# A change to a kernel

A Trainium2 kernel in raw Bass. Each change is traced through the code before it is run; then its result is given, and at the end why.

## The inputs

From the reference program:

~~~python
kernel_name = 'mk_vit_tower_postln_d2_tok_img768_r4_5e2490'
~~~

The reference program's inputs, by name, type and shape:

~~~text
x: float32 [16, 3, 96, 96]
L0_tok_conv_w: float32 [192, 3, 16, 16]
L0_tok_conv_b: float32 [192]
L0_tok_pos_table: float32 [1024, 192]
L0_attn_w_qkv: float32 [192, 576]
L0_attn_b_qkv: float32 [576]
L0_attn_w_proj: float32 [192, 192]
L0_attn_b_proj: float32 [192]
L0_ffn_ln1_g: float32 [192]
L0_ffn_ln1_b: float32 [192]
L0_ffn_in_w: float32 [576, 192]
L0_ffn_in_b: float32 [576]
L0_ffn_out_w: float32 [192, 192]
L0_ffn_out_b: float32 [192]
L0_ffn_mlp_w1: float32 [192, 768]
L0_ffn_mlp_b1: float32 [768]
L0_ffn_mlp_w2: float32 [768, 192]
L0_ffn_mlp_b2: float32 [192]
L0_ffn_ln2_g: float32 [192]
L0_ffn_ln2_b: float32 [192]
L0_ffn_gate_w: float32 [4, 192]
L0_ffn_gate_b: float32 [4]
L0_ffn_exp_w1: float32 [4, 192, 768]
L0_ffn_exp_b1: float32 [4, 768]
L0_ffn_exp_w2: float32 [4, 768, 192]
L0_ffn_exp_b2: float32 [4, 192]
L1_attn_Wq: float32 [192, 192]
L1_attn_bq: float32 [192]
L1_attn_Wk: float32 [192, 192]
L1_attn_bk: float32 [192]
L1_attn_Wv: float32 [192, 192]
L1_attn_bv: float32 [192]
L1_ffn_gumbel_weights: float32 [3]
L1_ffn_n1l_g: float32 [192]
L1_ffn_n1l_b: float32 [192]
L1_ffn_n1s_g: float32 [192]
L1_ffn_n1s_b: float32 [192]
L1_ffn_w_qkv: float32 [192, 576]
L1_ffn_w_proj: float32 [192, 192]
L1_ffn_b_proj: float32 [192]
L1_ffn_n2l_g: float32 [192]
L1_ffn_n2l_b: float32 [192]
L1_ffn_n2s_g: float32 [192]
L1_ffn_n2s_b: float32 [192]
L1_ffn_w_fc1: float32 [192, 768]
L1_ffn_b_fc1: float32 [768]
L1_ffn_w_fc2: float32 [768, 192]
L1_ffn_b_fc2: float32 [192]
~~~

## The kernel

This version passes the check below. Parts that the changes do not touch are left out, as marked.

~~~python
import numpy as np
import concourse.bass as bass
from concourse import mybir
from contextlib import ExitStack
F32 = mybir.dt.float32
F32R = mybir.dt.float32r
ALU = mybir.AluOpType
ACT = mybir.ActivationFunctionType
AX = mybir.AxisListType
IMAGES, IN_CH, SIDE_PX, PATCH = 16, 3, 96, 16
GRID = SIDE_PX // PATCH
SEQ = GRID * GRID
TOKENS = IMAGES * SEQ
DIM, HEADS, HIDDEN, EXPERTS = 192, 12, 768, 4
HEAD = DIM // HEADS
PATCH_K = IN_CH * PATCH * PATCH // 128
HALF = DIM // 2
REST = DIM - 128
TILE = 96
TILES = TOKENS // TILE
BLOCK = TOKENS // 2
BTILES = TILES // 2
HK = HIDDEN // 128
PAIRS = IMAGES // 2
BPAIRS = PAIRS // 2
PAIR = 2 * SEQ
SECOND = 64
ROWS = SECOND + SEQ
GROUP = 3
GROUPS = HEADS // GROUP
GK = GROUP * SEQ
GV = GROUP * HEAD
GW = GV + GROUP
STRIP = 32
STRIPS = HALF // STRIP
SHEADS = STRIP // HEAD
SCOLS = 2 * SHEADS * SEQ
TURNED_BANK = STRIPS
EPS = 1e-5
WARM = 4
BANK = 512
SLOT = 256
KEEP = (DIM, DIM // 2, DIM // 3)
COLS = ["A0_bq", "A0_bk0", "A0_bk1", "A0_bv", "A1_bq", "A1_bk0", "A1_bk1", "A1_bv", "A2_bq", "A2_bk"]
GCOLS = ["ln1_g", "ln1_b", "ln2_g", "ln2_b", "n1l_g", "n1l_b", "n1s_g", "n1s_b", "n2l_g", "n2l_b", "n2s_g", "n2s_b"]
HCOLS = ["M", "E0", "E1", "E2", "E3", "F"]
BROWS = ["conv_b", "A0_bp", "A1_bp", "mlp_b2", "A2_bv", "A3_bp", "fc2_b"]
GATE_AT = len(BROWS) * DIM
GUM_AT = GATE_AT + EXPERTS
NROWS = GUM_AT + 3
ID_AT = 0
HM_AT = ID_AT + 128
VM_AT = HM_AT + SHEADS
AM_AT = VM_AT + GROUPS * GW
GT_AT = AM_AT + PAIR
GE_AT = GT_AT + EXPERTS * EXPERTS
NCONST = GE_AT + EXPERTS * EXPERTS
MHA = {0: 0, 1: 1, 3: 2}
ROUNDS = ["M", "E0", "E1", "E2", "E3", "F"]
X_OF = {0: 0, 1: 1, 2: 4, 3: 5}
NORM_OF = {0: "a", 2: "c", 3: "n2"}
NORM_BEHIND = {("M", 0): "ln2", ("M", 1): "ln2", ("E3", 0): "b", ("E3", 1): "b", ("F", 0): "d", ("V2", 1): "d"}
def _front(a, b):
    return [("x", X_OF[a], b), ("k", a, b), ("q", a, b), ("vt", a, b)]
def _attend(a, b, before, norm, split, then):
    s, e, t, w = [[(n, a, b, i) for i in range(BPAIRS)] for n in "SETW"]
    v = [("v", a, b, j) for j in range(2)]
    out = [] if not before else [("z2", before[1])] if before[0] == 2 else [("O", *before)]
    o = [s[0]] + out + [e[0], s[1], e[1]] + ([("p", *before)] if before else [])
    if then[-1][0] == "h" and then[0] == ("x", 2, 0):
        return o + [t[0], then[0], s[2], v[0], e[2], w[0], s[3], v[1], e[3], t[1], then[2], w[1], t[2]] + split + [
            then[3], w[2], t[3], w[3]]
    o += [t[0], s[2], v[0], e[2]] + norm + [w[0], s[3]]
    if then[-1][0] == "h":
        return o + [then[0], e[3], t[1], v[1], w[1], t[2]] + split + [then[2], w[2], t[3], ("table", "gelu"), w[3], then[3]]
    return o + [then[0], e[3], t[1], v[1], w[1]] + _residual_norm(norm) + [then[1], t[2], then[2], w[2]] + split + [then[3], t[3], w[3]]
def _joined(first, second):
    return first[:-1] + [second[0], first[-1]] + second[1:]
def _residual_norm(norm):
    return [("nh",) + n[1:] for n in norm if n[1] in ("a", "c")]
def _hidden(rnd, b):
    return [("h", rnd, b, i) for i in range(HK // 2)]
# ... lines 83 to 128 left out
ORDER = _order()
SPLIT_X = [p[1:] for p in ORDER if p[0] == "x" and p[1] != X_OF[2]]
BOTH_X = [x for x in SPLIT_X if x[0] in (1, 3, 5, 6)]
SPLIT_A = [p[1] for p in ORDER if p[0] == "qs"]
def _vector_order():
    o = list(ORDER)
    def move(piece, behind):
        o.remove(piece)
        o.insert(o.index(behind) + 1, piece)
# ... lines 138 to 155 left out
def _scalar_order():
    o = list(ORDER)
    for i in (1, 0):
        o.remove(("h", "M", 0, i))
        o.insert(o.index(("T", 1, 1, 3)) + 1, ("h", "M", 0, i))
    o.remove(("h", "F", 0, 0))
    o.insert(o.index(("table", "gelu")) + 1, ("h", "F", 0, 0))
    o.insert(o.index(("T", 1, 1, 2)) + 1, ("table", "gelu"))
    return o
VECTOR_ORDER = _vector_order()
SCALAR_ORDER = _scalar_order()
IDLE = {
# ... lines 168 to 185 left out
GAINS = {1: (("ln1_g", "ln1_b"),) * 2, 3: (("ln2_g", "ln2_b"),) * 2,
         5: (("n1l_g", "n1l_b"), ("n1s_g", "n1s_b")), 6: (("n2l_g", "n2l_b"), ("n2s_g", "n2s_b"))}
TURNS = [p for p in ORDER if _emptying(p) is not None]
TURN = {p: i for i, p in enumerate(TURNS)}
EMPTIED = {}
# ... lines 191 to 194 left out
def _numbered(kind):
    return {p: i for i, p in enumerate([p for p in ORDER if p[0] == kind])}
HIDDEN_NO, SECOND_NO, SPLIT_NO, VALUES_NO = _numbered("h"), _numbered("s"), _numbered("ws"), _numbered("v")
NORMS = {"a": 2, "ln2": 1, "b": 1, "c": 2, "n2": 1, "d": 1}
LAST_NORM = ("d", 1)
NORM_NO, NORMED_FIRST, NORMED = {}, {}, {}
# ... lines 201 to 207 left out
WIDTH = {"V1": KEEP[1], "V2": KEEP[2]}
SECOND_BANKS = {s: 2 * s[2] for s in SECOND_NO}
SECOND_BANKS["s", "V1", 1] = 0
RESIDUAL_AT = {("vt", 0, 0): ("A0", 0), ("c", 1): ("A0", 1)}
# ... lines 212 to 218 left out
RESIDUAL_NO = {RESIDUAL_AT[p]: i for i, p in enumerate([p for p in ORDER if p in RESIDUAL_AT])}
def tower(nc, x, conv_w, pos, qkv0, proj0, inw, outw, mw1, mw2, ew1, ew2, eb2, gw, qkv2, proj2, qkv3, proj3,
          fw1, fw2, cols, gcols, hcols, brows, const, out):
    ctx = ExitStack()
    with ctx:
        def sb(name, shape, dt=F32):
            return ctx.enter_context(nc.sbuf_tensor(name, shape, dt))
        def sem(name):
            return ctx.enter_context(nc.semaphore(name))
# ... lines 228 to 241 left out
        const_sb = sb("const_sb", [128, NCONST])
# ... lines 243 to 253 left out
        KB = sb("KB", [HALF, 2, IMAGES, SHEADS, SEQ])
        H = sb("H", [TILE, TILES, DIM])
        RB = sb("RB", [TILE, TILES, DIM])
        Y = sb("Y", [TILE, TILES, DIM])
        NRM = sb("NRM", [TILE, TILES, DIM])
        XT = sb("XT", [128, 2, TOKENS])
        XH = sb("XT_hi", [128, 2, TOKENS], F32R)
        XL = sb("XT_lo", [128, TOKENS], F32R)
        VT3 = sb("VT3", [HALF, 2, IMAGES // 2, GROUP * SEQ])
        QT = sb("QT", [HALF, 2, TOKENS])
        KT = sb("KT", [HALF, 2, TOKENS])
        OT = KT
# ... lines 266 to 268 left out
        V = values[0:GK, :].rearrange("p (i g w) -> p i g w", i=IMAGES, g=GROUPS)
# ... lines 270 to 276 left out
        XP = values[0:PAIR, 0:PAIRS * DIM].rearrange("p (t c) -> p t c", t=PAIRS)
        P = sb("P", [ROWS, 2, HEADS, SEQ])
        PT = sb("PT", [GK, 2, GROUPS, ROWS])
        O = sb("O", [ROWS, BPAIRS, DIM])
# ... lines 281 to 291 left out
        L = sb("L", [TILE, TILES, EXPERTS])
        LX = sb("LX", [TILE, TILES, EXPERTS])
        LE = sb("LE", [TILE, TILES, EXPERTS])
# ... lines 295 to 299 left out
        G = [ctx.enter_context(nc.psum_tensor(f"G{i}", [128, 2, BANK], F32)) for i in range(2)]
        R = ctx.enter_context(nc.psum_tensor("R", [128, 4, BANK], F32))
        R_slots = R[:, :, :].rearrange("p b n -> p (b n)")
        h_dram = nc.dram_tensor("h_scratch", [TOKENS, DIM], F32).ap()
        def gslots(turn, parts, n):
            g = G[TURN[turn] % 2][0:parts, :, :].rearrange("p b n -> p (b n)")
            return g.rearrange("p (s c) -> p s c", c=SLOT)[:, 0:n, 0:DIM]
        def gbanks(turn, parts, n):
            return G[TURN[turn] % 2][0:parts, :, 0:n]
        def bt(b):
            return slice(b * BTILES, (b + 1) * BTILES)
        def bc(b):
            return slice(b * BLOCK, (b + 1) * BLOCK)
        def col(name, half):
            return cols_sb[:, COLS.index(name), half:half + 1]
        def gcol(name, k):
            return gcols_sb[:, GCOLS.index(name), k:k + 1]
        def row(name, parts, n):
            i = BROWS.index(name)
            return brows_sb[0:parts, i * DIM:(i + 1) * DIM].unsqueeze(1).broadcast_to([parts, n, DIM])
        LOADS = [f"x{t}" for t in range(BTILES + 1)] + ["conv_w0", "conv_w1", "conv_b", "pos0", "pos1", "ident", "brows", "const", "cols", "gcols", "qkv0", "qkv1", "qkv2",
                 "qkv3", "proj0", "proj1", "proj2", "proj3", "hcols", "gw", "eb2"]
        loaded = {n: sem("loaded_" + n) for n in LOADS}
        raw_loaded = [sem("raw_w1_loaded"), sem("raw_w2_loaded")]
        full = sem("turn_full")
# ... lines 325 to 328 left out
        kb_act = sem("keys_spread_act")
# ... lines 330 to 361 left out
        def wait_full(eng, turn):
            eng.wait_ge(full, TURN[turn] + 1)
        def wait_keys(eng, a, b):
            eng.wait_ge(kb_act, 2 * (2 * MHA[a] + b + 1))
            eng.wait_ge(kb_dve, 2 * (2 * MHA[a] + b + 1))
        def key_spread(a, b, half, j):
            g = gbanks(("k", a, b), HALF, BLOCK)[:, half, :].rearrange("p (i m) -> p i m", m=SEQ)
            return KB[:, half, b * IMAGES // 2:(b + 1) * IMAGES // 2, j, :], g, const_sb[0:HALF, HM_AT + j:HM_AT + j + 1]
# ... lines 370 to 382 left out
        def pair_no(a, b, t):
            return (2 * MHA[a] + b) * BPAIRS + t
        def wait_hid_free(eng, rnd, b):
            n = HIDDEN_NO["h", rnd, b, 0]
            before = [h for h in list(HIDDEN_NO)[:n] if HID_AT[h[1], h[2]] == HID_AT[rnd, b]]
            if before:
                eng.wait_ge(rfull, BTILES * (SECOND_NO["s", before[-1][1], before[-1][2]] + 1))
        def wait_slot_free(eng, r, i):
            if r >= 2 and i == 0:
                wait_full(eng, ("h", ROUNDS[r - 2], 1, HK // 2 - 1))
            elif r >= 2:
                eng.wait_ge(rfull, BTILES * (SECOND_NO["s", ROUNDS[r - 2], 1] + 1))
# ... lines 395 to 397 left out
            def load(name, dst, src):
                sp.dma_start(dst, src).then_inc(loaded[name], 16)
            def load_raw(i, src):
                if i >= 2:
                    sp.wait_ge(ws_hi, i - 1)
                    sp.wait_ge(ws_lo, i - 1)
                sp.dma_start(raw[i % 2][:], src).then_inc(raw_loaded[i % 2], 16)
# ... lines 405 to 446 left out
            def idle(piece, bank):
                for i in range(IDLE.get(piece, 0)):
                    mm(bank[:, 0:128], ident, ident, start=True, stop=True)
            def claim(turn):
                if TURN[turn] >= 2:
                    wait_emptied(pe, TURNS[TURN[turn] - 2])
                idle(turn, G[TURN[turn] % 2][:, 0, :])
            def mm_split(o, w, m, start, stop):
                mm(o, w[0], m[0], start=start, stop=False)
                mm(o, w[0], m[1], start=False, stop=False)
                return mm(o, w[1], m[0], start=False, stop=stop)
            def mm_stacked(o, w, columns, tokens):
                wide, rest = [p[:, 0, columns] for p in w], [p[:, 1, columns] for p in w]
                mm(o, wide[0], XH[:, 0, tokens], start=True, stop=False)
                mm(o, wide[0], XL[:, tokens], start=False, stop=False)
                mm(o, wide[1], XH[:, 0, tokens], start=False, stop=False)
                mm(o, rest[0], XH[:, 1, tokens], start=False, stop=False)
                return mm(o, rest[1], XH[:, 1, tokens], start=False, stop=True)
# ... lines 465 to 539 left out
            def values_of(a, b, j):
                turn = ("v", a, b, j)
                claim(turn)
                wait_emptied(pe, ("vt", a, b))
                g = gslots(turn, GK, 4)
                for i in range(4):
                    for k in range(2):
                        last = tr(g[:, i, k * HALF:(k + 1) * HALF], VT3[:, k, 4 * j + i, :], ident[0:HALF, 0:HALF])
                last.then_inc(full, 1)
# ... lines 549 to 596 left out
            def transpose_out(a, b):
                turn = ("O", a, b)
                claim(turn)
                pe.wait_ge(o_ready, pair_no(a, b, BPAIRS))
                g = gbanks(turn, HALF, BPAIRS * 2 * SECOND)
                for t in range(BPAIRS):
                    for k in range(2):
                        last = tr(g[:, k, 2 * SECOND * t:2 * SECOND * t + ROWS], O[:, t, k * HALF:(k + 1) * HALF], ident[0:ROWS, 0:ROWS])
                last.then_inc(full, 1)
            def hidden(rnd, b, i):
                r = ROUNDS.index("F" if rnd in WIDTH else rnd)
                turn = ("h", rnd, b, i)
                claim(turn)
                if i == 0:
                    pe.wait_ge(ws_hi, 2 * r + 1)
                    pe.wait_ge(ws_lo, 2 * r + 1)
                    n = SPLIT_X.index(({"M": 2, "F": 6, "V1": 6, "V2": 6}.get(rnd, 3), b)) + 1
                    pe.wait_ge(xs_hi, 2 * n)
                    pe.wait_ge(xs_lo, 2 * n)
                g = gbanks(turn, 128, BLOCK)
                w = w_parts[r % 2][0]
                keep = WIDTH.get(rnd)
                for u in range(2):
                    at = (2 * i + u) * 128
                    if rnd in WIDTH:
                        last = mm_split(g[:, u, :], [p[0:keep, 0, at:at + 128] for p in w],
                                        [XH[0:keep, 0, bc(b)], XL[0:keep, bc(b)]], True, True)
                    else:
                        last = mm_stacked(g[:, u, :], w, slice(at, at + 128), bc(b))
                last.then_inc(full, 1)
            def second(rnd, b, last_tile=False):
                r = ROUNDS.index("F" if rnd in WIDTH else rnd)
                no = SECOND_NO["s", rnd, b]
                first_bank = SECOND_BANKS["s", rnd, b]
                before = [s for s in list(SECOND_NO)[:no] if SECOND_BANKS[s] == first_bank]
                if before:
                    pe.wait_ge(rfree, BTILES * (SECOND_NO[before[-1]] + 1))
                if not last_tile:
                    idle(("s", rnd, b), R[:, first_bank, :])
                pe.wait_ge(ws_hi, 2 * r + 2)
                pe.wait_ge(ws_lo, 2 * r + 2)
                h = HIDDEN_NO["h", rnd, b, HK // 2 - 1] + 1
                pe.wait_ge(hid_hi, h)
                pe.wait_ge(hid_lo, h)
                width = WIDTH.get(rnd, DIM)
                src = hid[HID_AT[rnd, b]]
                apart = ("last tile", rnd, b) in ORDER
                for t in range(BTILES):
                    if apart and (t == BTILES - 1) != last_tile:
                        continue
                    at = BANK * first_bank + SLOT * t
                    for k in range(HK):
                        if rnd in WIDTH:
                            both = R_slots[0:TILE, at:at + 2 * width].rearrange("p (u c) -> p u c", u=2)
                            hi, lo = [p[:, k, t * TILE:(t + 1) * TILE] for p in src]
                            mm(both, hi, w_both[r % 2][1][:, k, :, 0:width], start=(k == 0), stop=False)
                            last = mm(R_slots[0:TILE, at:at + width], lo, w_parts[r % 2][1][0][:, k, 0:width],
                                      start=False, stop=(k == HK - 1))
                            continue
                        last = mm_split(R_slots[0:TILE, at:at + width], [p[:, k, t * TILE:(t + 1) * TILE] for p in src],
                                        [p[:, k, 0:width] for p in w_parts[r % 2][1]], k == 0, k == HK - 1)
                    last.then_inc(rfull, 1)
            def gate(b):
                pe.wait_ge(loaded["gw"], 16)
                wait_emptied(pe, ("x", 3, b))
                claim(("gate", b))
                for t in range(BTILES):
                    at = b * BLOCK + t * TILE
                    for k in range(2):
                        last = mm(gbanks(("gate", b), TILE, BTILES * EXPERTS)[:, 0, t * EXPERTS:(t + 1) * EXPERTS],
                                  XT[:, k, at:at + TILE], gw_sb[:, k, :], start=(k == 0), stop=(k == 1))
                last.then_inc(full, 1)
            def transpose_comb():
                pe.wait_ge(comb_ready, 1)
                claim(("ct",))
                g = gbanks(("ct",), EXPERTS, BLOCK)
                for t in range(TILES):
                    at = (t % BTILES) * TILE
                    last = tr(g[:, t // BTILES, at:at + TILE], comb[:, t, :], ident[0:TILE, 0:TILE])
                last.then_inc(full, 1)
            def expert_biases(b):
                if b == 0:
                    pe.wait_ge(loaded["eb2"], 16)
                    wait_emptied(pe, ("ct",))
                claim(("cb", b))
                for t in range(BTILES):
                    at = b * BLOCK + t * TILE
                    last = mm(gslots(("cb", b), TILE, BTILES)[:, t, :], combT[:, at:at + TILE], eb2_sb[:],
                              start=True, stop=True)
                last.then_inc(full, 1)
            def single_scores(b):
                claim(("s2", b))
                wait_emptied(pe, ("k", 2, b))
                wait_emptied(pe, ("q", 2, b))
                g = gbanks(("s2", b), PAIR, BLOCK)
                for t in range(BPAIRS):
                    at = b * BLOCK + t * PAIR
                    for k in range(2):
                        last = mm(g[:, 0, t * PAIR:(t + 1) * PAIR], QT[:, k, at:at + PAIR], KT[:, k, at:at + PAIR],
                                  start=(k == 0), stop=(k == 1))
                last.then_inc(full, 1)
            def single_transpose(b):
                pe.wait_ge(single, 2 * b + 2)
                claim(("t2", b))
                g = gbanks(("t2", b), PAIR, BLOCK)
                for t in range(BPAIRS):
                    last = tr(g[:, 0, t * PAIR:(t + 1) * PAIR], P1[b][:, t, :], ident[0:PAIR, 0:PAIR])
                last.then_inc(full, 1)
            def single_mix(b):
                claim(("z2", b))
                wait_emptied(pe, ("t2", b))
                pe.wait_ge(xp_loaded[b], 16)
                g = gbanks(("z2", b), HALF, BLOCK)
                for t in range(BPAIRS):
                    for k in range(2):
                        last = mm(g[:, k, t * PAIR:(t + 1) * PAIR], XP[:, b * BPAIRS + t, k * HALF:(k + 1) * HALF],
                                  P1T[:, b * BPAIRS + t, :], start=True, stop=True)
                last.then_inc(full, 1)
            pe.wait_ge(warm_set, 1)
            for i in range(WARM):
                mm(R[0:HALF, 2, 0:BLOCK], QT[:, 0, 0:HALF], QT[:, 0, 0:BLOCK], start=True, stop=True)
            for kind, *at in ORDER:
                if kind == "c":
                    patches(*at)
                elif kind == "x":
                    tokens_to_channels(*at)
                elif kind in ("k", "q", "vt"):
                    project(kind, *at)
                elif kind == "v":
                    values_of(*at)
                elif kind == "S":
                    scores(*at)
                elif kind == "T":
                    transpose_probs(*at)
                elif kind == "W":
                    mix(*at)
                elif kind == "O":
                    transpose_out(*at)
                elif kind == "p":
                    project_out(*at)
                elif kind == "h":
                    hidden(*at)
                elif kind == "s":
                    second(*at)
                elif kind == "last tile":
                    second(*at, last_tile=True)
                elif kind == "gate":
                    gate(*at)
                elif kind == "ct":
                    transpose_comb()
                elif kind == "cb":
                    expert_biases(*at)
                elif kind == "s2":
                    single_scores(*at)
                elif kind == "t2":
                    single_transpose(*at)
                elif kind == "z2":
                    single_mix(*at)
        @block.scalar
        def _(act):
            A = nc.scalar.activation
            act_steps = [0]
            def out_of(turn, ins):
                ins.then_inc(emptied[TURN[turn] % 2], 1)
            def channels(k, b):
                turn = ("x", k, b)
                if (k, b) not in SPLIT_X:
                    return
                wait_full(act, turn)
                g = gbanks(turn, 128, BLOCK)
                whole, upper = XT[:, :, bc(b)], XH[:, :, bc(b)]
                if k in GAINS and (k, b) not in BOTH_X:
                    for a in range(2):
                        gain, shift = GAINS[k][b]
                        A(whole[:, a, :], g[:, a, :], ACT.Identity, bias=gcol(shift, a), scale=gcol(gain, a)).then_inc(act_step, 1)
                        act_steps[0] += 1
                    act.wait_ge(act_step, act_steps[0])
                for a, rows in ((0, slice(0, 128)), (1, slice(REST, 128))):
                    if (k, b) in BOTH_X:
                        gain, shift = GAINS[k][b]
                        if a == 1:
                            act.wait_ge(xs_sum, 2 * BOTH_X.index((k, b)) + 1)
                        A(upper[rows, a, :], g[rows, a, :], ACT.Identity, bias=gcol(shift, a)[rows, :],
                          scale=gcol(gain, a)[rows, :]).then_inc(xs_hi, 1)
                    else:
                        src = whole if k in GAINS else g
                        A(upper[rows, a, :], src[rows, a, :], ACT.Copy).then_inc(xs_hi, 1)
            def value_channels(a, b):
                turn = ("vt", a, b)
                n = VALUES_NO["v", a, b, 0]
                if n:
                    wait_full(act, list(VALUES_NO)[n - 1])
                wait_full(act, turn)
                for k in range(2):
                    out_of(turn, A(VT3[:, k, :, :].rearrange("p i (r m) -> p i r m", r=GROUP),
                                   gbanks(turn, HALF, BLOCK)[:, k, :].rearrange("p (i m) -> p i m", m=SEQ)
                                   .unsqueeze(2).broadcast_to([HALF, IMAGES // 2, GROUP, SEQ]), ACT.Copy))
            def keys_or_queries(n, a, b):
                turn = (n, a, b)
                wait_full(act, turn)
                if n == "k" and a != 2:
                    for half in range(2):
                        if half == 1:
                            act.wait_ge(kb_dve, 2 * (2 * MHA[a] + b) + 1)
                        dst, src, mask = key_spread(a, b, half, 0)
                        bias = 0.0 if a == 3 else col(f"A{a}_bk0", half)
                        A(dst, src, ACT.Identity, bias=bias, scale=mask).then_inc(kb_act, 1)
                    return
                g = gbanks(turn, HALF, BLOCK)
                for i in range(2):
                    dst = (KT if n == "k" else QT)[:, i, bc(b)]
                    if a == 3:
                        out_of(turn, A(dst, g[:, i, :], ACT.Copy))
                    else:
                        out_of(turn, A(dst, g[:, i, :], ACT.Identity, bias=col(f"A{a}_b{n}", i)))
            def weights(a, b, t):
                n = pair_no(a, b, t)
                p = P[:, n % 2, :, :].rearrange("p h m -> p (h m)")
                scale = HEAD ** -0.5
                if a == 0:
                    act.wait_ge(scored, n + 1)
                    if n >= 2:
                        act.wait_ge(turned, n - 1)
                    A(p.rearrange("p (g n) -> p g n", g=STRIPS), R[0:ROWS, 0:STRIPS, 0:SCOLS], ACT.Square, bias=1.0,
                      scale=scale).then_inc(shifted, 1)
                else:
                    act.wait_ge(shifted, n + 1)
                    A(p, p, ACT.Exp, scale=scale).then_inc(probs, 1)
            def copy_transposed(a, b, t):
                n = pair_no(a, b, t)
                act.wait_ge(turned, n + 1)
                if n >= 2:
                    act.wait_ge(mixed, n - 1)
                dst, src = PT[:, n % 2, :, :].rearrange("p g r -> p (g r)"), R[0:GK, TURNED_BANK, 0:GROUPS * ROWS]
                (A(dst, src, ACT.Identity, bias=1.0) if a == 0 else A(dst, src, ACT.Copy)).then_inc(pt_ready, 1)
            def values_of(a, b, j):
                turn = ("v", a, b, j)
                wait_full(act, turn)
                if (a, b, j) == (0, 0, 0):
                    wait_emptied(act, ("c", 1))
                    act.wait_ge(loaded["const"], 16)
                    act.wait_ge(loaded["brows"], 16)
                src = gslots(turn, GK, 4).rearrange("p i (g c) -> p i g c", g=GROUPS)
                at = b * IMAGES // 2 + 4 * j
                for h in range(GROUP):
                    ch = slice(h * HEAD, (h + 1) * HEAD)
                    out_of(turn, A(V[:, at:at + 4, :, ch], src[:, :, :, ch], ACT.Identity, bias=0.0,
                                   scale=vmask[:, 0, h * HEAD:h * HEAD + 1]))
            def attention_out(a, b):
                turn = ("O", a, b)
                wait_full(act, turn)
                for k in range(2):
                    src = gbanks(turn, HALF, BPAIRS * 2 * SECOND)[:, k, :].rearrange("p (i r) -> p i r", r=SECOND)[:, :, 0:SEQ]
                    dst = OT[:, k, bc(b)].rearrange("p (i m) -> p i m", m=SEQ)
                    out_of(turn, A(dst, src, ACT.Copy) if a == 3 else
                           A(dst, src, ACT.Identity, bias=col(f"A{a}_bv", k)))
            def gelu(rnd, b, i):
                turn = ("h", rnd, b, i)
                n = HIDDEN_NO[turn]
                tmp = hid_tmp[:, n % 2, :].rearrange("p (u t) -> p u t", u=2)
                if n == 0:
                    act.wait_ge(loaded["hcols"], 16)
                if n >= 2:
                    act.wait_ge(hid_lo, n - 1)
                wait_full(act, turn)
                bias = HCOLS.index("F" if rnd in WIDTH else rnd)
                for u in range(2):
                    out_of(turn, A(tmp[:, u, :], gbanks(turn, 128, BLOCK)[:, u, :], ACT.Gelu,
                                   bias=hcols_sb[:, bias, 2 * i + u:2 * i + u + 1]))
                if rnd in WIDTH:
                    return
                wait_emptied(act, turn)
                if i == 0:
                    wait_hid_free(act, rnd, b)
                dst = hid[HID_AT[rnd, b]][0][:, 2 * i:2 * i + 2, :]
                if (rnd, b) in BRANCH:
                    j = BRANCH[rnd, b]
                    A(dst, tmp, ACT.Identity, bias=0.0, scale=gum[:, j:j + 1]).then_inc(hid_hi, 1)
                else:
                    A(dst, tmp, ACT.Copy).then_inc(hid_hi, 1)
            for i in range(2):
                ks = slice(i * PATCH_K // 2, (i + 1) * PATCH_K // 2)
                act.dma_start(conv_sb[:, ks, :], conv_w[:, ks, :]).then_inc(loaded[f"conv_w{i}"], 16)
            act.dma_start(conv_b[:], brows[0:DIM].partition_broadcast(TILE)).then_inc(loaded["conv_b"], 16)
            act.dma_start(pos_sb[:, bt(0), :], pos[:, bt(0), :]).then_inc(loaded["pos0"], 16)
            act.dma_start(const_sb[:, 0:HM_AT], const[:, 0:HM_AT]).then_inc(loaded["ident"], 16)
            act.dma_start(cols_sb[:], cols).then_inc(loaded["cols"], 16)
            act.dma_start(const_sb[:, HM_AT:], const[:, HM_AT:]).then_inc(loaded["const"], 16)
            act.dma_start(gcols_sb[:], gcols).then_inc(loaded["gcols"], 16)
            act.wait_ge(loaded["conv_w0"], 16)
            act.wait_ge(loaded["conv_w1"], 16)
            A(conv_parts[0], conv_sb, ACT.Copy).then_inc(conv_hi, 1)
            act.wait_ge(loaded["cols"], 16)
            act.wait_ge(loaded["gcols"], 16)
            act.wait_ge(loaded["ident"], 16)
            A(idle[:], const_sb[:, 0:1], ACT.Exp)
            for kind, *at in SCALAR_ORDER:
                if kind == "x":
                    channels(*at)
                elif kind == "cs":
                    act.wait_ge(loaded[f"x{BTILES}"], 16)
                    for t in range(BTILES):
                        A(patch_parts[0][:, t, :, :], xp_sb[:, 1, t, :, :], ACT.Copy).then_inc(conv_hi, 1)
                elif kind in ("k", "q"):
                    keys_or_queries(kind, *at)
                elif kind == "vt":
                    value_channels(*at)
                elif kind == "v":
                    values_of(*at)
                elif kind == "E":
                    weights(*at)
                elif kind == "table":
                    A(idle[:], const_sb[:, 0:1], {"exp": ACT.Exp, "gelu": ACT.Gelu}[at[0]])
                elif kind == "T":
                    copy_transposed(*at)
                elif kind == "O":
                    attention_out(*at)
                elif kind == "h":
                    gelu(*at)
                elif kind == "comb":
                    act.wait_ge(logit_diff, 1)
                    A(LE[:], LX[:], ACT.Tanh).then_inc(logit_tanh, 1)
                elif kind == "ct":
                    wait_full(act, ("ct",))
                    out_of(("ct",), A(combT.rearrange("p (b t) -> p b t", b=2), gbanks(("ct",), EXPERTS, BLOCK), ACT.Copy))
                elif kind == "e2":
                    b = at[0]
                    p = P1[b]
                    act.wait_ge(single, 2 * b + 1)
                    A(p, p, ACT.Exp, scale=DIM ** -0.5).then_inc(single_exp, 1)
                elif kind == "t2":
                    turn, b = ("t2", at[0]), at[0]
                    wait_full(act, turn)
                    out_of(turn, A(P1T[:, b * BPAIRS:(b + 1) * BPAIRS, :].rearrange("p t m -> p (t m)"),
                                   gbanks(turn, PAIR, BLOCK)[:, 0, :], ACT.Copy))
                elif kind == "z2":
                    turn = ("z2", at[0])
                    wait_full(act, turn)
                    out_of(turn, A(OT[:, :, bc(at[0])], gbanks(turn, HALF, BLOCK), ACT.Copy))
        @block.vector
        def _(dve):
            v = nc.vector
            steps = [0]
            def link(ins):
                ins.then_inc(dve_step, 1)
                steps[0] += 1
                dve.wait_ge(dve_step, steps[0])
            def out_of(turn, ins):
                ins.then_inc(emptied[TURN[turn] % 2], 1)
            def wait_resid(stage, b):
                dve.wait_ge(resid, RESIDUAL_NO[stage, b] + 1)
            def row_statistics(src, ts):
                for t in ts:
                    v.bn_stats(bst[:, t, :], src[:, t, :]).then_inc(dve_step, 1)
                    steps[0] += 1
            def deviations(norm, ts):
                for t in ts:
                    v.bn_aggr(mv[:, t, :], bst[:, t, :]).then_inc(dve_step, 1)
                    steps[0] += 1
                dve.wait_ge(dve_step, steps[0])
                at = slice(ts[0], ts[-1] + 1)
                var = mv[:, at, 1]
                if NORMS[norm] == 2:
                    link(v.tensor_scalar(shifted_var[:, 1, at], var, 1.0 + EPS, EPS * EPS, ALU.mult, ALU.add))
                v.tensor_scalar(shifted_var[:, 0, at], var, EPS, None, ALU.add).then_inc(stats, 1)
            def statistics(norm, b):
                ts = range(b * BTILES, (b + 1) * BTILES)
                if norm in NORM_OF.values():
                    a = {n: a for a, n in NORM_OF.items()}[norm]
                    wait_emptied(dve, ("p", a, b))
                    row_statistics(Y, ts)
                else:
                    rnd = [r for r, n in NORM_BEHIND.items() if n == norm and r[1] == b][0]
                    dve.wait_ge(rfree, BTILES * (SECOND_NO["s", *rnd] + 1))
                    row_statistics(RB if norm == "b" else Y, ts[2:])
                dve.wait_ge(dve_step, steps[0])
                deviations(norm, ts[2:] if (norm, b) == LAST_NORM else ts)
            def normalise_tiles(dst, src, i, ts):
                for t in ts:
                    v.tensor_scalar(dst[:, t, :], src[:, t, :], mv[:, t, 0:1], rs[:, i, t:t + 1],
                                    ALU.subtract, ALU.mult).then_inc(normed, 1)
            def normalise(norm, b, residual=False):
                src = RB if norm == "b" else Y
                if norm in ("a", "c"):
                    dst, i = (H, 0) if residual else (NRM, 1)
                else:
                    dst, i = (NRM if norm in ("ln2", "n2") else H), 0
                ts = range(b * BTILES, (b + 1) * BTILES)
                if (norm, b) == LAST_NORM:
                    dve.wait_ge(rstd, NORM_NO[norm, b] + 2)
                    ts = ts[2:]
                else:
                    dve.wait_ge(rstd, NORM_NO[norm, b] + 1)
                normalise_tiles(dst, src, i, ts)
            def patch_rows(b):
                dve.wait_ge(loaded[f"pos{b}"], 16)
                if b == 0:
                    dve.wait_ge(loaded["conv_b"], 16)
                link(v.tensor_tensor(pos_sb[:, bt(b), :], pos_sb[:, bt(b), :],
                                     conv_b[:].unsqueeze(1).broadcast_to([TILE, BTILES, DIM]), ALU.add))
                wait_full(dve, ("c", b))
                out_of(("c", b), v.tensor_tensor(H[:, bt(b), :], gslots(("c", b), TILE, BTILES), pos_sb[:, bt(b), :], ALU.add))
            def lower_part(k, b):
                i = SPLIT_X.index((k, b))
                turn = ("x", k, b)
                whole, upper, lower = XT[:, :, bc(b)], XH[:, :, bc(b)], XL[:, bc(b)]
                g = gbanks(turn, 128, BLOCK)
                if (k, b) in BOTH_X:
                    wait_full(dve, turn)
                    gain, shift = GAINS[k][b]
                    for a in (1, 0):
                        if a == 0:
                            dve.wait_ge(xs_hi, 2 * i + 1)
                        v.tensor_scalar(whole[:, a, :], g[:, a, :], gcol(gain, a), gcol(shift, a), ALU.mult,
                                        ALU.add).then_inc(xs_sum, 1)
                    wait_emptied(dve, turn)
                src = g if k not in GAINS else whole
                dve.wait_ge(xs_hi, 2 * i + (1 if k not in GAINS else 2))
                v.tensor_tensor(lower, src[:, 0, :], upper[:, 0, :].bitcast(F32), ALU.subtract).then_inc(xs_lo, 1)
                if k not in GAINS:
                    dve.wait_ge(xs_hi, 2 * i + 2)
                v.tensor_tensor(upper[0:REST, 1, :], src[REST:128, 1, :], upper[REST:128, 1, :].bitcast(F32),
                                ALU.subtract).then_inc(xs_lo, 1)
            def qkv_upper(a):
                dve.wait_ge(loaded[f"qkv{a}"], 16)
                if a == 1:
                    wait_full(dve, ("c", 1))
                elif a == 3:
                    dve.wait_ge(rfull, BTILES * (SECOND_NO["s", "E3", 0] + 1))
                v.tensor_copy(qkv_parts[a][0], qkv_sb[a][:]).then_inc(qs_hi, 1)
            def spread_keys(a, b):
                if a == 0:
                    dve.wait_ge(loaded["const"], 16)
                    dve.wait_ge(loaded["cols"], 16)
                wait_full(dve, ("k", a, b))
                for half in (1, 0):
                    if half == 0:
                        dve.wait_ge(kb_act, 2 * (2 * MHA[a] + b) + 1)
                    dst, src, mask = key_spread(a, b, half, 1)
                    if a == 3:
                        ins = v.tensor_scalar(dst, src, mask, None, ALU.mult)
                    else:
                        ins = v.tensor_scalar(dst, src, mask, col(f"A{a}_bk1", half), ALU.mult, ALU.add)
                    ins.then_inc(kb_dve, 1)
            def weights(a, b, t):
                n = pair_no(a, b, t)
                dve.wait_ge(scored, n + 1)
                s = R[0:ROWS, 0:STRIPS, 0:SCOLS].rearrange("p g (h m) -> p g h m", m=SEQ)
                m = mx[:, n % 2, :].rearrange("p (g h) -> p g h", g=STRIPS)
                link(v.tensor_reduce(m, s, AX.X, ALU.max))
                dve.wait_ge(turned, n - 1)
                v.tensor_tensor(P[:, n % 2, :, :].rearrange("p (g h) m -> p g h m", g=STRIPS), s,
                                m.unsqueeze(3).broadcast_to([ROWS, STRIPS, HEADS // STRIPS, SEQ]),
                                ALU.subtract).then_inc(shifted, 1)
            def normalise_mixed(a, b, t):
                n = pair_no(a, b, t)
                dve.wait_ge(mixed, n + 1)
                o = R[0:ROWS, TURNED_BANK, 0:GROUPS * GW].rearrange("p (g w) -> p g w", w=GW)
                link(v.reciprocal(rden[:, n % 2, :, :], o[:, :, GV:GW]))
                if t == 0 and n > 0:
                    wait_full(dve, ("O", (0, 1, 3)[(n - 1) // PAIRS], (n - 1) % PAIRS // BPAIRS))
                v.tensor_tensor(O[:, t, :].rearrange("p (g s d) -> p g s d", g=GROUPS, s=GROUP),
                                o[:, :, 0:GV].rearrange("p g (s d) -> p g s d", s=GROUP),
                                rden[:, n % 2, :, :].unsqueeze(3).broadcast_to([ROWS, GROUPS, GROUP, HEAD]),
                                ALU.mult).then_inc(o_ready, 1)
            def add_projection(a, b):
                turn = ("p", a, b)
                wait_full(dve, turn)
                wait_resid(f"A{a}", b)
                out_of(turn, v.tensor_tensor(Y[:, bt(b), :], gslots(turn, TILE, BTILES), RB[:, bt(b), :], ALU.add))
            def hidden_lower(rnd, b, i):
                n = HIDDEN_NO["h", rnd, b, i]
                tmp = hid_tmp[:, n % 2, :]
                if rnd in WIDTH:
                    wait_emptied(dve, ("h", rnd, b, i))
                    j = BRANCH[rnd, b]
                    v.tensor_scalar(hid[HID_AT[rnd, b]][0][:, 2 * i:2 * i + 2, :].rearrange("p u t -> p (u t)"), tmp,
                                    gum[:, j:j + 1], None, ALU.mult).then_inc(hid_hi, 1)
                dve.wait_ge(hid_hi, n + 1)
                hi, lo = [p[:, 2 * i:2 * i + 2, :].rearrange("p u t -> p (u t)") for p in hid[HID_AT[rnd, b]]]
                if (rnd, b) in BRANCH:
                    j = BRANCH[rnd, b]
                    v.scalar_tensor_tensor(out=lo, in0=tmp, scalar=gum[:, j:j + 1], in1=hi.bitcast(F32), op0=ALU.mult,
                                           op1=ALU.subtract).then_inc(hid_lo, 1)
                else:
                    v.tensor_tensor(lo, tmp, hi.bitcast(F32), ALU.subtract).then_inc(hid_lo, 1)
            def weight_upper(r, i):
                dve.wait_ge(raw_loaded[i], 16 * (r + 1))
                wait_slot_free(dve, r, i)
                v.tensor_copy(w_parts[r % 2][i][0], raw[i][:]).then_inc(ws_hi, 1)
            def second_sum(rnd, b):
                no = SECOND_NO["s", rnd, b]
                width = WIDTH.get(rnd, DIM)
                norm = NORM_BEHIND.get((rnd, b))
                for i in range(BTILES):
                    t = b * BTILES + i
                    if i == 2 and norm:
                        dve.wait_ge(rfree, BTILES * no + 2)
                        row_statistics(RB if norm == "b" else Y, range(t - 2, t))
                        if (norm, b) == LAST_NORM:
                            dve.wait_ge(dve_step, steps[0])
                            deviations(norm, range(t - 2, t))
                            dve.wait_ge(rstd, NORM_NO[norm, b] + 1)
                            normalise_tiles(H, Y, 0, range(t - 2, t))
                    at = BANK * SECOND_BANKS["s", rnd, b] + SLOT * i
                    ps = R_slots[0:TILE, at:at + width]
                    if i % 2 == 0:
                        dve.wait_ge(rfull, BTILES * no + min(i + 2, BTILES))
                    if rnd in ("M", "F"):
                        if i == 0:
                            wait_resid(rnd, b)
                        ins = v.tensor_tensor(Y[:, t, :], ps, RB[:, t, :], ALU.add)
                    elif rnd in WIDTH:
                        if i == 0:
                            dve.wait_ge(rfree, BTILES * no)
                        link(v.tensor_tensor(Y[:, t, 0:width], ps, Y[:, t, 0:width], ALU.add))
                        second_half = R_slots[0:TILE, at + width:at + 2 * width]
                        ins = v.tensor_tensor(Y[:, t, 0:width], second_half, Y[:, t, 0:width], ALU.add)
                    else:
                        e = int(rnd[1])
                        if i == 0:
                            if e == 0:
                                wait_resid("E", b)
                            else:
                                dve.wait_ge(rfree, BTILES * (SECOND_NO["s", f"E{e - 1}", b] + 1))
                            if e == 1:
                                wait_emptied(dve, ("cb", b))
                        ins = v.scalar_tensor_tensor(out=RB[:, t, :], in0=ps, scalar=comb[:, t, e:e + 1],
                                                     in1=RB[:, t, :], op0=ALU.mult, op1=ALU.add)
                    ins.then_inc(rfree, 1)
            EE = EXPERTS * EXPERTS
            def logits(b):
                turn = ("gate", b)
                wait_full(dve, turn)
                out_of(turn, v.tensor_tensor(
                    L[:, bt(b), :], gbanks(turn, TILE, BTILES * EXPERTS)[:, 0, :].rearrange("p (t e) -> p t e", e=EXPERTS),
                    brows_sb[0:TILE, GATE_AT:GATE_AT + EXPERTS].unsqueeze(1).broadcast_to([TILE, BTILES, EXPERTS]), ALU.add))
            def rank():
                wait_emptied(dve, ("gate", 0))
                wait_emptied(dve, ("gate", 1))
                link(v.tensor_reduce(lm[:, 0, :], L[:], AX.X, ALU.max))
                link(v.tensor_tensor(LX[:], L[:], lm[:, 0, :].unsqueeze(2).broadcast_to([TILE, TILES, EXPERTS]),
                                     ALU.subtract))
                mine = L[:].unsqueeze(3).broadcast_to([TILE, TILES, EXPERTS, EXPERTS])
                other = L[:].unsqueeze(2).broadcast_to([TILE, TILES, EXPERTS, EXPERTS])
                for m, op, at in ((gtm, ALU.is_gt, GT_AT), (gem, ALU.is_ge, GE_AT)):
                    link(v.tensor_tensor(m[:].rearrange("p t (e f) -> p t e f", e=EXPERTS), other, mine, op))
                    link(v.tensor_tensor(m[:], m[:], const_sb[0:TILE, at:at + EE].unsqueeze(1)
                                         .broadcast_to([TILE, TILES, EE]), ALU.mult))
                link(v.tensor_tensor(gtm[:], gtm[:], gem[:], ALU.add))
                link(v.tensor_reduce(L[:], gtm[:].rearrange("p t (e f) -> p t e f", e=EXPERTS), AX.X, ALU.add))
                link(v.tensor_scalar(L[:], L[:], 1.5, 0.5, ALU.is_lt, ALU.mult))
                link(v.tensor_tensor(LE[:], LX[:], L[:], ALU.mult))
                link(v.tensor_reduce(lm[:, 1, :], LE[:], AX.X, ALU.add))
                v.tensor_tensor(LX[:], LX[:], lm[:, 1, :].unsqueeze(2).broadcast_to([TILE, TILES, EXPERTS]),
                                ALU.subtract).then_inc(logit_diff, 1)
            def combine_weights():
                dve.wait_ge(logit_tanh, 1)
                v.scalar_tensor_tensor(out=comb[:], in0=LE[:], scalar=1.0, in1=L[:], op0=ALU.add,
                                       op1=ALU.mult).then_inc(comb_ready, 1)
                dve.wait_ge(comb_ready, 1)
            def single_softmax(b):
                wait_full(dve, ("s2", b))
                pairs = slice(b * BPAIRS, (b + 1) * BPAIRS)
                p = P1[b]
                out_of(("s2", b), v.tensor_tensor(
                    p, gbanks(("s2", b), PAIR, BLOCK)[:, 0, :].rearrange("p (t m) -> p t m", m=PAIR),
                    amask.unsqueeze(1).broadcast_to([PAIR, BPAIRS, PAIR]), ALU.add))
                wait_emptied(dve, ("s2", b))
                link(v.tensor_reduce(st1[:, 0, pairs], p, AX.X, ALU.max))
# ... lines 1167 to 1227 left out
        def _(pool):
            g = nc.gpsimd
            steps = [0]
            def link(ins):
                ins.then_inc(pool_step, 1)
                steps[0] += 1
                pool.wait_ge(pool_step, steps[0])
            def residual(stage, b):
                def add(first, second):
                    return g.tensor_tensor(RB[:, bt(b), :], first[:, bt(b), :], second, ALU.add)
                def small(i):
                    return browss[0:TILE, i, :].unsqueeze(1).broadcast_to([TILE, BTILES, DIM])
# ... lines 1240 to 1263 left out
            def inverse_deviation(norm, b):
                n = NORMS[norm]
                parts = [(0, BTILES)] if (norm, b) != LAST_NORM else [(0, 2), (2, BTILES)]
                for i, (lo, hi) in enumerate(parts):
                    at = slice(b * BTILES + lo, b * BTILES + hi)
                    pool.wait_ge(stats, NORM_NO[norm, b] + 1 + i)
                    g.tensor_tensor(rs[:, 0:n, at], shifted_var[:, 0:n, at], mhalf[:, 0:n, lo:hi], ALU.pow).then_inc(rstd, 1)
            def weight_lower(r, i):
                pool.wait_ge(ws_hi, SPLIT_NO["ws", r, i] + 1)
                hi, lo = w_parts[r % 2][i]
                g.tensor_tensor(lo, raw[i][:], hi.bitcast(F32), ALU.subtract).then_inc(ws_lo, 1)
            def set_ones():
                ones = vmask[:, :, GV:GW].unsqueeze(1).broadcast_to([GK, IMAGES, GROUPS, GROUP])
                g.tensor_copy(V[:, :, :, GV:GW], ones).then_inc(ones_set, 1)
# ... lines 1278 to 1295 left out
            for piece in ORDER:
# ... lines 1297 to 1313 left out
                if piece == ("c", 1):
                    pool.wait_ge(loaded["const"], 16)
                    wait_emptied(pool, ("c", 1))
                    set_ones()
                if kind == "branches":
                    branch_sums()
HID_AT = {(r, b): b for r in ROUNDS for b in range(2)}
HID_AT["V1", 1], HID_AT["V2", 1] = 0, 1
BRANCH = {("F", 1): 0, ("V1", 1): 1, ("V2", 1): 2}
# ... lines 1323 to 1341 left out
def _by_strip(w):
    w = w.reshape(w.shape[:-1] + (STRIPS, 2, SHEADS, HEAD))
    return np.moveaxis(w, -3, -4).reshape(w.shape[:-4] + (DIM,))
def _spread(b, j):
    return np.where(np.arange(DIM) // HEAD % SHEADS == j, b, np.float32(0))
def _position_ids(n, side=32):
    boundaries = np.arange(1.0 / side, 1.0, 1.0 / side, dtype=np.float32)
    frac = np.arange(0.0, 1.0 - 1e-06, 1.0 / n, dtype=np.float32)
    at = np.searchsorted(boundaries, frac, side="right")
    return (at[:, None] * side + at).reshape(-1)
def kernel(**inputs):
# ... lines 1353 to 1355 left out
    def channels(w):
        return w.reshape(2, HALF, -1).transpose(1, 0, 2)
    def stacked(w):
        return np.stack([w[0:128], np.concatenate([w[128:], w[128:]])], axis=1)
    def padded(w):
        return np.stack([w[0:128], np.concatenate([np.zeros_like(w[128:]), w[128:]])], axis=1)
    def striped(w):
        return np.concatenate([_by_strip(w[:, 0:DIM]), _by_strip(w[:, DIM:2 * DIM]), w[:, 2 * DIM:]], axis=1)
    def hidden(w):
        return w.reshape(HK, 128, -1).transpose(1, 0, 2)
# ... lines 1366 to 1372 left out
    cols = [_by_strip(qb[0:DIM]), _spread(k0, 0), _spread(k0, 1), qb[2 * DIM:], _by_strip(ib[0:DIM]), _spread(k1, 0), _spread(k1, 1), ib[2 * DIM:],
            a["L1_attn_bq"], a["L1_attn_bk"]]
    gcols = [a["L0_ffn_" + n] for n in ("ln1_g", "ln1_b", "ln2_g", "ln2_b")]
    gcols += [a["L1_ffn_" + n] for n in ("n1l_g", "n1l_b", "n1s_g", "n1s_b", "n2l_g", "n2l_b", "n2s_g", "n2s_b")]
    cols = np.stack(cols).reshape(len(COLS), 2, HALF).transpose(2, 0, 1)
    gcols = np.stack(gcols, axis=1)
    gcols = np.stack([gcols[0:128], gcols[REST:]], axis=2)
    hcols = np.concatenate([a["L0_ffn_mlp_b1"][None], a["L0_ffn_exp_b1"], a["L1_ffn_b_fc1"][None]])
    hcols = hcols.reshape(len(HCOLS), HK, 128).transpose(2, 0, 1)
# ... lines 1382 to 1384 left out
    ins = {
# ... lines 1386 to 1393 left out
        "fw1": stacked(a["L1_ffn_w_fc1"]), "fw2": hidden(a["L1_ffn_w_fc2"]),
        "cols": cols, "gcols": gcols, "hcols": hcols, "brows": brows, "const": _constants(),
    }
    nc = _bacc.Bacc("TRN2", target_bir_lowering=False, num_devices=1)
    arrays, args = {}, []
    for name, v in ins.items():
        v = np.ascontiguousarray(v)
        arrays["in_" + name] = v
        args.append(nc.dram_tensor("in_" + name, v.shape, mybir.dt.from_np(v.dtype), kind="ExternalInput").ap())
    res = nc.dram_tensor("out_dram", (TOKENS, DIM), F32, kind="ExternalOutput").ap()
# ... lines 1404 to 1407 left out
~~~

## The check

Each version is built for the chip and then run in the instruction-level simulator with its race detector on. The run must end, and the outputs must be finite and agree with the reference within bounds. A version can fail by a data race, a semaphore race, a deadlock, NaN or inf, wrong values, a read of memory that it has not written, or a refusal by the build. The simulator fills memory that was never written with NaN and refuses most reads of bytes that still belong to an earlier tile.

## Change 1, to the kernel above

~~~diff
--- before.py
+++ after.py
@@ -765,6 +765,8 @@
                 wait_full(act, turn)
                 g = gbanks(turn, 128, BLOCK)
                 whole, upper = XT[:, :, bc(b)], XH[:, :, bc(b)]
+                if (k, b) == (1, 0):
+                    act.wait_ge(loaded["gcols"], 16)
                 if k in GAINS and (k, b) not in BOTH_X:
                     for a in range(2):
                         gain, shift = GAINS[k][b]
@@ -887,7 +889,6 @@
             act.wait_ge(loaded["conv_w1"], 16)
             A(conv_parts[0], conv_sb, ACT.Copy).then_inc(conv_hi, 1)
             act.wait_ge(loaded["cols"], 16)
-            act.wait_ge(loaded["gcols"], 16)
             act.wait_ge(loaded["ident"], 16)
             A(idle[:], const_sb[:, 0:1], ACT.Exp)
             for kind, *at in SCALAR_ORDER:
@@ -1003,6 +1004,8 @@
                 g = gbanks(turn, 128, BLOCK)
                 if (k, b) in BOTH_X:
                     wait_full(dve, turn)
+                    if (k, b) == (1, 0):
+                        dve.wait_ge(loaded["gcols"], 16)
                     gain, shift = GAINS[k][b]
                     for a in (1, 0):
                         if a == 0:
~~~

### Trace

1. The hunks in order.
   - Hunk 1, scalar `channels`: adds `act.wait_ge(loaded["gcols"], 16)` when `(k, b) == (1, 0)`, after `wait_full(act, turn)`, before any use of `gcol`.
   - Hunk 2, scalar preamble: removes `act.wait_ge(loaded["gcols"], 16)` between the waits on `cols` and `ident`.
   - Hunk 3, vector `lower_part`: adds `dve.wait_ge(loaded["gcols"], 16)` for `(1, 0)` inside the `BOTH_X` branch, after `wait_full(dve, turn)`.
   - Memory touched: `gcols_sb`, written by one DMA; semaphore `loaded["gcols"]`. No bank, shape or index changes.

2. Who writes `gcols_sb`? The line is `act.dma_start(gcols_sb[:], gcols).then_inc(loaded["gcols"], 16)`, issued from the scalar queue ahead of all compute. The semaphore goes 0 to 16 through one DMA. The Trainium skill's DMA page says that only the full 16 means that all data has landed; both new waits ask for exactly 16. No other printed increment of that name exists, so the value stays 16 and later waits for it pass.

3. Who reads `gcols_sb` on the scalar engine? `gcol(...)` appears in `channels` only, in two places: the `k in GAINS and (k, b) not in BOTH_X` branch, and the `BOTH_X` branch. `GAINS` has keys 1, 3, 5, 6, and `BOTH_X` takes every `SPLIT_X` entry with first index in (1, 3, 5, 6). `SPLIT_X` is all x pieces except `X_OF[2]` = 4. Hence all gain pieces that reach the body are in `BOTH_X`; the first branch never runs.

4. Is `(1, 0)` the first gain piece in the scalar order? `X_OF = {0: 0, 1: 1, 2: 4, 3: 5}`: x 1 feeds attention 1, x 3 the experts, x 5 attention 3, x 6 the final feed-forward. By data flow layer 0's ln1 comes first, and block 0 before block 1. `_order` is left out, so the literal list is not visible. `_scalar_order` only moves `("h", "M", 0, i)` and `("h", "F", 0, 0)` and inserts a gelu table; no x moves. `hidden` confirms the chain: round M uses x index 2, experts 3, F 6. x 2 is not in `GAINS`.

5. Could `("x", 1, 1)` precede `("x", 1, 0)`? The helper `_attend(a, b, ...)` places `then[0]` inside the attention of block b, and `_joined` splices first before second. `EMPTIED` and wait numbers follow the same list. Attention 0 block 0 leads into block 1 and then attention 1; numbering such as `2 * MHA[a] + b` for `kb_act` makes block 0's keys come before block 1's, because `wait_keys` counts cumulatively: `(1, 0)` keys need 2*(2+0+1) = 6 increments and `(1, 1)` need 8. If x(1,1) preceded x(1,0), the K of block 1 could still come later, but `_front(a, b)` lists x, k, q, vt per block. The printed numbering thus supports `(1, 0)` first, and ACT executes in program order after its wait.

6. Vector readers: `gcol(gain, a)` and `gcol(shift, a)` in `lower_part`, inside `BOTH_X`. Earlier, did DVE have any wait on `gcols`? None is printed; its visibility came through ACT: the scalar engine had waited before publishing anything. Which path remains? Block `(1, 0)`, half a=1 runs with no wait on `xs_hi`; the new direct wait stands just before it. For later pieces, DVE has already passed 16, so the DMA is ordered before them. `_vector_order` is partly out of sight; its moves could reorder x pieces.

7. Suppose a moved vector piece put `(1, 1)` ahead of `(1, 0)`. `dve.wait_ge(xs_hi, 2 * i + 1)` with i from `SPLIT_X` is cumulative, as is `xs_lo`, which `hidden` waits at 2*n. Such a swap would make those counts lie, so the ordering of x pieces is held by the counters.

8. Does another engine read `gcols_sb`? The GpSimd code printed uses `browss` and `mhalf`; `gcol` is absent there and in the PE code printed. The left-out pool lines cannot be inspected, but gains are per-channel columns used with the transposed x.

9. Did the removed wait order something else? It stood between `cols` and `ident`; `cols`, `ident` are still awaited, and `const` is waited in `values_of`, in `spread_keys` and by pool. For the scalar engine, `key_spread` reads mask columns `HM_AT + j` from `const_sb`, loaded by `loaded["const"]`. On ACT, does `keys_or_queries("k", 0, 0)` wait for `const`? With half 0 there is no such wait printed; `wait_full(act, turn)` is all, and the first `const` wait on ACT is in `values_of` (0,0,0), which comes after k.

10. Was the mask read covered by the removed wait? The `const` DMA is issued before the `gcols` DMA on the same queue. The DMA page says completion is not FIFO per issuing engine, so a wait on `gcols` never proved `const` landed. The order must come otherwise: pool waits `const` at `("c", 1)`, and ACT's half 1 needs `kb_dve`, whereas half 0 precedes it. The half 0 order comes from unseen lines, perhaps PE's; the removed wait concerned another semaphore and different bytes, so it supplied no edge to it.

11. Deadlock: the DMA has no wait before it, so both new waits are met.

12. Riskiest access is DVE's read for `(1, 0)`, a=1, closed by `dve.wait_ge(loaded["gcols"], 16)`. No fault is found in the printed lines; a pass is expected.

Verdict before the run: it passes the check (chance of passing: 90 in 100).

### Result

The version failed with a data race.

~~~text
RaceCondition: Single-core race (core 0)
READ(const_sb) without proper synchronization with prior op WRITE(const_sb) that updates loaded_const to 16, but this READ only waited on loaded_const >= 0. The prior op is SDMA packets on HWDGE queue of Activation (qActDynamicHW) engines 0,1,2,3,4,5,6,7,8,9,10,11,12,13,14,15 (#6 on engine 0).
Prior Instruction I-3028 : ACT DMACopy out=[dt.float32@const_sb_set+128:[[438, 128], [1, 310]]] in=[dt.float32@in_const_set+128:[[438, 128], [1, 310]]] queue=qActDynamicHW mode=Copy oob_is_err=True cce_op=AluOpType.bypass single_packet=False ant_dge_precooked=True  update:S[loaded_const]+=16
Current Instruction I-3044 : ACT Activation wait:S[turn_full]>=3 out=[dt.float32@KB_set:[[2304, 96], [72, 8], [1, 36]]] in=[dt.float32@G0_set:[[1024, 96], [1, 288]], dt.float32@cols_sb_set+2:[[20, 96], [1, 1]], dt.float32@const_sb_set+128:[[438, 96], [1, 1]], 0] func=ActivationFunctionType.Identity  update:S[keys_spread_act]++1
~~~

## Trying a fix

The message pairs I-3028, the DMA of 310 columns into `const_sb` from column 128, with I-3044, an ACT Identity that reads column 128 knowing only `loaded_const` >= 0. Its bias at `cols_sb_set+2` is `A0_bk0`, half 0, so it is `key_spread(0, 0, 0, 0)`. ACT's first printed wait for `const` stands later, in `values_of`. Step 9 saw that gap; step 10 wrongly dismissed the removed wait. The `gcols` DMA follows `const` on the same queue; both span 128 partitions and use 16 engines. Each engine's semaphore write is strongly ordered after its earlier writes, so `gcols` at 16 also proved `const` landed. Deleting the preamble's `gcols` wait removed that cover. ACT needs its own wait for 16 before its first mask read; placed there, it leaves the preamble free. The other printed mask reads on ACT come later, and `spread_keys` has its own wait.

~~~diff
--- before.py
+++ after.py
@@ -798,4 +798,6 @@
                 wait_full(act, turn)
                 if n == "k" and a != 2:
+                    if (a, b) == (0, 0):
+                        act.wait_ge(loaded["const"], 16)
                     for half in range(2):
                         if half == 1:
~~~

ACT now waits for the full 16 of `loaded["const"]` before I-3044, and its later mask reads follow in program order. The DMA is issued earlier on ACT without a wait, so no deadlock arises, and no count changes. The remaining risk is another reader, likely in left-out lines on PE or GpSimd, that also leaned on the old `gcols` wait through ACT; the printed readers of `cols`, `gcols` and `const` have waits of their own. Chance of passing: 88 in 100.

The patched version passed the check.

The pass confirms that ACT's own wait for `const` closes the race and that both `gcols` waits can stay where the change put them; the patched version was not run on a chip. The patch cures the fault and gives up none of the change. It makes the `const` wait in ACT's `values_of` redundant. The forecast's risk in left-out PE or GpSimd lines was a guess, and no run tested any of the change's three hunks alone.

## Why change 1 failed

The deciding rule is on the Trainium skill's DMA page: a strongly ordered semaphore increment lands after every earlier write from its SDMA engine. Before the change, the preamble's `gcols` wait thus guarded the mask too; the `ident` wait guards only columns up to `HM_AT`. On a chip the mask could be read before it lands; no run shows how often.

The trace in hindsight. Step 10 went wrong in saying that "a wait on `gcols` never proved `const` landed" and that the removed wait "supplied no edge to it". The non-FIFO warning it cited concerns a later copy that uses fewer engines than the earlier one; the same passage orders the increment after earlier writes on each engine. The engine counts were not worked out, although the host's `gcols[0:128]`, stacked on axis 2, gives 128 partitions, and `const_sb` is `[128, NCONST]`.

Step 10 then assumed that half 0's order "must come otherwise", "perhaps PE's", although the printed `keys_or_queries` showed only `wait_full` before the read. Step 9 had set the question correctly. Step 12's "No fault is found" rested on this false closure.

Step 6 also overstated one point: the scalar engine increments `conv_hi` before the old `gcols` wait, so it had not "waited before publishing anything"; this slip played no part in the race.

To carry over. When a wait on one DMA's semaphore is moved or removed, list the earlier DMAs of the same queue that it also covered, which are those whose engines the awaited DMA also uses; work out the engine count of each. Then check that every reader of those earlier buffers is still ordered after its load, by a wait of its own or through another engine's.
